# Graph network layer with edge messages, grouped attention, MLP and layer norm

A Trainium2 kernel in Tile, and a series of changes to it. Each change is traced through the code, then its result is given.

The kernel walks 128 blocks of 1,024 edges: it gathers source rows into `xs`, multiplies edge features by `we` into `pe` banks, forms relu messages in place, and sums them per node window with one-hot matmuls in `group_sums` and `edge_place`, which add into the chunk's `xT`. Between the edge steps a `Work` object emits pieces of the attention and dense generators for 16 chunks of 512 nodes. TensorE follows the code's order over the whole edge loop, and the Vector and Scalar engines follow it until block `NV`. Tiles come from tagged pools with few slots (`pe` two, `at` four, most node tags one), and a slot passes on only after every access of its earlier tile; semaphores for data are inserted by the framework. If the destination windows prove too wide at run time, a general path under `tc.If(wide > 0)` recomputes the result.

## The inputs

The reference program's inputs, by name, type and shape:

~~~text
x: float32 [8192, 256]
src: int32 [131072]
dst: int32 [131072]
edge_attr_64: float32 [131072, 64]
L0_gnn_w_e: float32 [64, 256]
L0_gnn_b_e: float32 [256]
L0_gnn_w1: float32 [256, 256]
L0_gnn_b1: float32 [256]
L0_gnn_w2: float32 [256, 256]
L0_gnn_b2: float32 [256]
L0_gnn_bn1_g: float32 [256]
L0_gnn_bn1_b: float32 [256]
L0_gnn_in_w: float32 [768, 256]
L0_gnn_in_b: float32 [768]
L0_gnn_out_w: float32 [256, 256]
L0_gnn_out_b: float32 [256]
L0_gnn_bn2_g: float32 [256]
L0_gnn_bn2_b: float32 [256]
L0_gnn_m_w1: float32 [256, 512]
L0_gnn_m_b1: float32 [512]
L0_gnn_m_w2: float32 [512, 256]
L0_gnn_m_b2: float32 [256]
L0_gnn_bn3_g: float32 [256]
L0_gnn_bn3_b: float32 [256]
~~~

## The kernel

This version passes the check below. Parts that the changes do not touch are left out, as marked.

~~~python
from contextlib import ExitStack
import concourse.bass as bass
import concourse.tile as tile
from concourse import mybir
from concourse.bass import ds
from concourse.masks import make_identity
from concourse._compat import with_exitstack
FP = mybir.dt.float32
I32 = mybir.dt.int32
AF = mybir.ActivationFunctionType
ALU = mybir.AluOpType
AX = mybir.AxisListType
PSUM = bass.MemoryType.PSUM
DRAM = bass.MemoryType.DRAM
PE = mybir.EngineType.PE
P = 128
N, C, E, ED, H, NPG = 8192, 256, 131072, 64, 4, 32
DH = C // H
KC = C // P
BE = 1024
NB = E // BE
NH = 4
WN = P // NH
TJ = BE // NH // P
TB = NH * TJ
QR = 32
EQ = P // QR
NPB = N // NB
WB = 160
WL = 48
CH = 512
NCH = N // CH
BPC = NB // NCH
TN = CH // P
GT = P // NPG
NX = 20
BUFS = 6
RUN = 3
FETCHED = [44, 54, 64, 76, 86, 98]
FROM = 26
ND = 2
NV = 24
TAIL = 104
SPLIT = 122
AGG_ROWS = N + 2 * P
AHEAD = 10.0
LATE = 12.0
TAIL_LATE = 9.9
STARTS = [4.8, 7.5, 13.2, 17.0, 20.5]
TE = 1
RS = 1.0 / (1.0 + 1e-5) ** 0.5
LN_EPS = 1e-5
REST = -1.0
PAUSE = -2.0
AFTER = -3.0
def slack(b):
    p = min(max(0.5, b / NB), (b + 1) / NB) if b < NB // 2 else max(min(0.5, (b + 1) / NB), b / NB)
    return min(WL, -8 * (-(2 + 2 * WL * (p * (1 - p)) ** 0.5) // 8))
SLACK = [int(slack(b)) for b in range(NB)]
def first_node(b):
    return b * NPB - SLACK[b]
def window(b):
    return NPB + 2 * SLACK[b]
VECS = ["b1", "b2", "bn1_g", "bn1_b", "in_b", "out_b", "bn2_g", "bn2_b", "m_b1", "m_b2", "bn3_g", "bn3_b"]
@with_exitstack
def gnn_kernel(ctx: ExitStack, tc: tile.TileContext, x, src, dst, edge_attr, w, out):
    nc = tc.nc
    const = ctx.enter_context(tc.tile_pool(name="const", bufs=1))
    dram = ctx.enter_context(tc.tile_pool(name="dram", bufs=1, space=DRAM))
    srcd = const.tile([P, ND * NH, TJ], I32, name="srcd")
# ... lines 71 to 76 left out
    ident = const.tile([P, P], FP, name="ident")
    make_identity(nc, ident)
    iota_n = const.tile([P, WB], FP, name="iota_n")
    nc.gpsimd.iota(iota_n, pattern=[[1, WB]], base=0, channel_multiplier=0, allow_small_or_imprecise_dtypes=True)
    iota_p = const.tile([P, 1], FP, name="iota_p")
    nc.gpsimd.iota(iota_p, pattern=[[0, 1]], base=0, channel_multiplier=1, allow_small_or_imprecise_dtypes=True)
    eps_t = const.tile([P, 1], FP, name="eps_t")
    nc.vector.memset(eps_t, LN_EPS)
    sel = const.tile([P, P], FP, name="sel")
    nc.vector.memset(sel, 0.0)
    for h in range(2):
        nc.vector.memset(sel[h * ED : h * ED + 1, :], 1.0)
    xb = dram.tile([N, C], FP, name="xb")
    agg = dram.tile([AGG_ROWS, C], FP, name="agg")
    srci = const.tile([P, NB, TB], I32, name="srci")
    rel = const.tile([P, NB, TB], FP, name="rel")
    wrow = const.tile([P, NB], FP, name="wrow")
    width = const.tile([1, 1], I32, name="width")
    we = const.tile([P, C], FP, name="we")
    be = const.tile([P, C], FP, name="be")
    w1 = const.tile([P, KC, C], FP, name="w1")
    w2 = const.tile([P, KC, C], FP, name="w2")
    mw1 = const.tile([P, KC, 2 * C], FP, name="mw1")
    mw2 = const.tile([P, 2 * KC, C], FP, name="mw2")
    inT = const.tile([P, KC, 3 * C], FP, name="inT")
    outT = const.tile([P, KC, C], FP, name="outT")
    nrows = sum(w[v].shape[0] // P for v in VECS)
    vec = const.tile([P, nrows], FP, name="vec")
# ... lines 105 to 110 left out
    def v_(name, i=0, n=1):
        return vec[:, col[name][0] + i : col[name][0] + i + n]
    bd = const.tile([P, TN, H, GT, NPG], FP, name="bd")
    s1 = const.tile([P, KC], FP, name="s1")
    s2 = const.tile([P, KC], FP, name="s2")
    s3 = const.tile([P, KC], FP, name="s3")
    s12 = const.tile([P, KC], FP, name="s12")
    cA = const.tile([P, KC], FP, name="cA")
    c3 = const.tile([P, KC], FP, name="c3")
    diag = const.tile([P, KC, P], FP, name="diag")
    c3row = const.tile([P, C], FP, name="c3row")
    fast = ExitStack()
    epool = fast.enter_context(tc.tile_pool(name="edge", bufs=1))
    npool = fast.enter_context(tc.tile_pool(name="node", bufs=1))
    pps = fast.enter_context(tc.tile_pool(name="fast_ps", bufs=1, space=PSUM))
    def bank():
        return pps.tile([P, CH], FP, name="at", tag="at", bufs=4)
    def bank2():
        return pps.tile([P, 2, CH], FP, name="pe", tag="pe", bufs=2)
    xs_of, fetches, marks, mark_at, setup = {}, [], [], [0.0, 0], [True]
    def mark(ps, ins):
        if marks and marks[-1][1] is ps.tensor:
            marks.pop()
        marks.append([mark_at[0], ps.tensor, ins])
    def matmul(ps, *args, **kw):
        mark(ps, nc.tensor.matmul(ps, *args, **kw).ins)
    def turn(ps, *args):
        ins = nc.tensor.transpose(ps, *args).ins
        if setup[0]:
            mark(ps, ins)
    def begin(t, spread=0.0):
        new = marks[mark_at[1] :]
        for i, m in enumerate(new):
            m[0] += spread * (i + 1) / len(new)
        mark_at[:] = [t, len(marks)]
    def hold_fetches():
        i = 0
        former = None
        for n, fetch in fetches:
            if former:
                tc.add_manual_dep(
# ... lines 152 to 157 left out
            if i:
                tc.add_manual_dep(
# ... lines 160 to 162 left out
    def gather(b):
        xs = epool.tile([P, NH, TJ, C], FP, name="xs", tag="xs", bufs=BUFS)
        for h in range(NH):
            for j in range(TJ):
                if b in FETCHED and h * TJ + j == TB - 1:
                    continue
                idx = srcd[:, b * NH + h, j : j + 1] if b < ND else srci[:, b, h * TJ + j : h * TJ + j + 1]
                fetches.append((
                    b * TB + h * TJ + j,
                    nc.gpsimd.indirect_dma_start(
                        out=xs[:, h, j, :],
                        out_offset=None,
                        in_=x if b < NX else xb[:, :],
                        in_offset=bass.IndirectOffsetOnAxis(ap=idx, axis=0),
                    ).ins,
                ))
        xs_of[b] = xs
    last_src = const.tile([P, P], I32, name="last_src")
    xf_of = {}
    def row_stream():
        for b in FETCHED:
            xf = xf_of[b] = epool.tile([P, C], FP, name="xf", tag="xf", bufs=2)
            for r in range(QR):
                _, rows = nc.values_load_multi_w_load_instructions(
                    last_src[b : b + 1, r * EQ : (r + 1) * EQ], engines=[mybir.EngineType.SP], min_val=0, max_val=N - 1,
                    skip_runtime_bounds_check_because="src holds rows of x, as for the gathers",
                )
                for m, row in enumerate(rows):
                    nc.sync.dma_start(xf[m * QR + r : m * QR + r + 1, :], xb[ds(row, 1), :])
                yield
    rows_to_come = row_stream()
    quota = [0]
    def fetch_rows(b):
        quota[0] += RUN if b >= FROM else 0
    def some_rows():
        if quota[0]:
            quota[0] -= 1
            next(rows_to_come, None)
    ea_of = {}
    def load_edges(b):
        ea = ea_of[b] = epool.tile([P, QR + NH * EQ * ED], FP, name="ea", tag="ea", bufs=4)
        for j in range(TJ):
            for i in range(ED // QR):
                p0, c0 = j * ED + i * QR, (1 - i) * QR
                nc.sync.dma_start(
                    ea[p0 : p0 + QR, c0 : c0 + NH * EQ * ED].rearrange("r (g d) -> r g d", g=NH),
                    edge_attr[b * BE : (b + 1) * BE, :].rearrange("(g j r m) d -> j r g (m d)", j=TJ, r=QR, m=EQ)[j],
                )
    gather(0)
    gather(1)
    eaT_of, spots = {}, []
    def between():
        for do in spots:
            do()
    def edge_transpose(b):
        ea = ea_of.pop(b)
        eaT = eaT_of[b] = epool.tile([P, NH * EQ, QR], FP, name="eaT", tag="eaT", bufs=2)
        nc.vector.transpose(eaT, ea[:, QR:].rearrange("p (g d) -> p g d", d=ED)[:, :, :QR])
    pe_of, msg_of, oh_of, pw_of, newest = {}, {}, {}, {}, {}
    def edge_products(b, pairs=range(0, NH, 2)):
        eaT = eaT_of[b].rearrange("p (h m) r -> p h (m r)", h=NH)
        for h in pairs:
            pe = bank2().rearrange("p i (u c) -> p i u c", u=2)
            half = [slice(i * ED, (i + 1) * ED) for i in range(2)]
            if b < NX:
                for i, rows in enumerate(half):
                    matmul(
                        pe[:, i], sel[rows, :], be[rows, None, :].to_broadcast([ED, 2, C]), start=True, stop=False, skip_group_check=True
                    )
            for u in range(2):
                for i, rows in enumerate(half):
                    matmul(
                        pe[:, i, u, :], eaT[rows, h + u], we[rows, :], start=(b >= NX), stop=True, skip_group_check=True
                    )
            pe_of[b, h] = pe
    loaded = [3]
    def next_edges(b):
        if b < NB:
            edge_transpose(b)
        ahead = 2 + (b >= 24) + (b >= 26)
        while loaded[0] < min(b + ahead, NB - 1):
            loaded[0] += 1
            load_edges(loaded[0])
        fetch_rows(b - 2)
    def edge_messages(b, pairs=range(0, NH, 2), of_pair=range(2)):
        xs = xs_of[b]
        if b not in msg_of:
            msg_of[b] = xs
        msg = msg_of[b]
        n = 2 if b < NB - 1 else 1
        for h in pairs:
            pe = pe_of[b, h]
            for u in of_pair[::n]:
                hs = slice(h + u, h + u + n)
                if h + u + n == NH and b in FETCHED:
                    for us, js, rows in (
                        (slice(0, 2), slice(0, TJ - 1), xs[:, h:]), (slice(0, 1), slice(TJ - 1, TJ), xs[:, h:]),
                        (slice(1, 2), slice(TJ - 1, TJ), xf_of[b]),
                    ):
                        rows = rows[:, None, None, :] if rows is xf_of[b] else rows[:, us, js].rearrange("p u i c -> p i u c")
                        nc.vector.tensor_add(
                            msg[:, h:][:, us, js].rearrange("p u i c -> p i u c"), pe[:, js, us, :], rows
                        )
                    nc.scalar.activation(msg[:, hs], msg[:, hs], AF.Relu)
                    continue
                for js in [slice(0, TJ)] if n == 2 or h + u < NH - 1 else [slice(j, j + 1) for j in range(TJ)]:
                    nc.vector.tensor_add(
                        msg[:, hs, js].rearrange("p u i c -> p i u c"), pe[:, js, u : u + n, :],
                        xs[:, hs, js].rearrange("p u i c -> p i u c"),
                    )
                    nc.scalar.activation(msg[:, hs, js], msg[:, hs, js], AF.Relu)
        between()
    def edge_hot(b):
        oh = oh_of[b] = epool.tile([P, TB, WN], FP, name="oh", tag="oh", bufs=2)
        for t0 in range(0, TB, TB // 2):
            ts = slice(t0, t0 + TB // 2)
            nc.vector.tensor_tensor(
                oh[:, ts],
                iota_n[:, None, :WN].to_broadcast([P, TB // 2, WN]),
                rel[:, b, ts, None].to_broadcast([P, TB // 2, WN]),
                ALU.is_equal,
            )
    def group_sums(pw, i, b, turns):
        for h, j in turns:
            matmul(
                pw[h * WN : (h + 1) * WN, i, :], oh_of[b][:, h * TJ + j, :], msg_of[b][:, h, j, :],
                start=(j == 0), stop=(j == TJ - 1), skip_group_check=True,
            )
    def some_sums(b, turns):
        if b not in pw_of:
            pw_of[b] = pps.tile([P, 2, C], FP, name="pw", tag="at", bufs=4)
        group_sums(pw_of[b], 0, b, turns)
    def pair_sums(i, blocks):
        if not i:
            pw_of[blocks[0]] = pps.tile([P, 2, C], FP, name="pw", tag="at", bufs=4)
        group_sums(pw_of[blocks[0]], i, blocks[i], [(h, j) for j in range(TJ) for h in range(NH)])
    def edge_sums(blocks):
        n = len(blocks)
        pw = pw_of.pop(blocks[0], None)
        if pw is None:
            pw = pps.tile([P, 2, C], FP, name="pw", tag="at", bufs=4)
            for i, b in enumerate(blocks):
                group_sums(pw, i, b, [(h, j) for j in range(TJ) for h in range(NH)])
        ws = epool.tile([P, 2, C], FP, name="ws", tag="ws", bufs=2)
        newest["ws"] = nc.scalar.copy(ws[:, :n], pw[:, :n]).ins
        oh2 = epool.tile([P, 2, WB], FP, name="oh2", tag="oh2")
        for i, b in enumerate(blocks):
            wn = window(b)
            nc.vector.tensor_scalar(oh2[:, i, :wn], iota_n[:, :wn], wrow[:, b : b + 1], None, ALU.is_equal)
        return blocks, ws, oh2
    def edge_place(blocks, ws, oh2):
        l2 = pps.tile([P, KC, C], FP, name="l2", tag="at", bufs=4)
        last = len(blocks) - 1
        n = first_node(blocks[0])
        for i, b in enumerate(blocks):
            at, wn = first_node(b) - n, window(b)
            for k in range(KC):
                matmul(
                    l2[:, k, at : at + wn], ws[:, i, k * P : (k + 1) * P], oh2[:, i, :wn],
                    start=(i == 0 and k == 0), stop=(i == last), skip_group_check=True,
                )
        end = max(first_node(b) + window(b) for b in blocks)
        for c in range(max(n, 0) // CH, (min(end, N) - 1) // CH + 1):
            assert chunk[c]["v"]
            a, z = max(n, c * CH), min(end, (c + 1) * CH)
            xT = chunk[c]["xT"][:, :, a - c * CH : z - c * CH]
            newest["xT"] = nc.vector.tensor_add(xT, l2[:, :, a - n : z - n], xT).ins
    chunk = [{} for _ in range(NCH)]
    stated = [True]
    def load_nodes(n0, st, pool):
        xn = st["xn"] = pool.tile([P, TN, C], FP, name="xn", tag="xn", bufs=4)
        nc.sync.dma_start(xn, x[ds(n0, CH), :].rearrange("(t p) c -> p t c", p=P))
    with tc.tile_pool(name="setup", bufs=1) as sp:
        srci_r = npool.tile([P, BE], I32, name="srci_r", tag="y")
        nc.sync.dma_start(srci_r, src.rearrange("(s e) -> s e", s=NB))
        load_edges(0)
        dsti_r = npool.tile([P, BE], I32, name="dsti_r", tag="h1")
        for h in range(2):
            nc.sync.dma_start(we[h * ED : (h + 1) * ED, :], w["w_e"])
        load_edges(1)
        nc.sync.dma_start(be, w["b_e"][None, :].to_broadcast([P, C]))
        nc.sync.dma_start(dsti_r, dst.rearrange("(s e) -> s e", s=NB))
        nc.sync.dma_start(last_src, src.rearrange("(s e) -> s e", s=NB)[:, BE - P :])
        in_r = npool.tile([P, 3 * KC, C], FP, name="in_r", tag="m1")
        out_r = npool.tile([P, KC, C], FP, name="out_r", tag="vn")
        vec_r = npool.tile([nrows, P], FP, name="vec_r", tag="pr")
# ... lines 349 to 351 left out
        nc.sync.dma_start(in_r, w["in_w"].rearrange("(o p) c -> p o c", p=P))
        load_nodes(0, chunk[0], npool)
        nc.sync.dma_start(out_r, w["out_w"].rearrange("(o p) c -> p o c", p=P))
        load_nodes(CH, chunk[1], npool)
        srcf = npool.tile([P, NH * TJ, EQ, QR], FP, name="srcf", tag="zT")
        nc.vector.tensor_copy(srcf, srci_r.rearrange("s (t r m) -> s t m r", r=QR, m=EQ))
        for h in range(NH):
            ps = bank()[:, : TJ * NB].rearrange("p (j s) -> p j s", j=TJ)
            for j in range(TJ):
                nc.tensor.transpose(ps[:, j, :], srcf[:, h * TJ + j].rearrange("s m r -> s (m r)"), ident)
            nc.vector.tensor_copy(srci[:, :, h * TJ : (h + 1) * TJ].rearrange("p s j -> p j s"), ps)
        for b in range(2):
            edge_transpose(b)
            load_edges(b + 2)
        begin(STARTS[0])
        edge_products(0, (0,))
        begin(STARTS[1])
        edge_products(0, (2,))
        next_edges(2)
        edge_messages(0)
        nc.vector.memset(bd, 0.0)
        def turned(rows, cols, no):
            for o in range(0, no, 2):
                ps = bank().rearrange("p (k n) -> p k n", k=KC)
                for i in range(2):
                    for k in range(KC):
                        turn(ps[:, k, i * P : (i + 1) * P], rows[:, o + i, k * P : (k + 1) * P], ident)
                nc.scalar.copy(cols[:, :, o * P : (o + 2) * P], ps)
        begin(STARTS[2])
# ... lines 381 to 384 left out
        for s, g in ((s1, "bn1_g"), (s2, "bn2_g"), (s3, "bn3_g")):
            nc.vector.tensor_scalar(s, v_(g, 0, KC), RS, None, ALU.mult)
        nc.vector.tensor_add(s12, s1, s2)
        t1 = sp.tile([P, KC], FP, name="t1")
        t2 = sp.tile([P, KC], FP, name="t2")
# ... lines 390 to 394 left out
        t3 = sp.tile([P, KC], FP, name="t3")
# ... lines 396 to 398 left out
        dstf = npool.tile([P, NH * TJ, EQ, QR], FP, name="dstf", tag="oT")
        nc.vector.tensor_copy(dstf, dsti_r.rearrange("s (t r m) -> s t m r", r=QR, m=EQ))
        dst3 = dstf.rearrange("s (h j) m r -> s h (j m r)", j=TJ)
        lo = sp.tile([P, NH], FP, name="lo")
        hi = sp.tile([P, NH], FP, name="hi")
# ... lines 404 to 415 left out
        base = sp.tile([P, 1], FP, name="base")
        top = sp.tile([P, 1], FP, name="top")
        wide_by = sp.tile([P, 1], FP, name="wide_by")
# ... lines 419 to 429 left out
        over = sp.tile([P, 3, NH], FP, name="over")
# ... lines 431 to 435 left out
        worst = sp.tile([P, 1], FP, name="worst")
        nc.vector.tensor_reduce(worst, over.rearrange("p a h -> p (a h)"), AX.X, ALU.max)
        lo2 = npool.tile([P, NH, WN], FP, name="lo2", tag="qk")
        nc.vector.tensor_copy(lo2, lo[:, :, None].to_broadcast([P, NH, WN]))
        iota_w = sp.tile([P, 1], FP, name="iota_w")
        nc.vector.tensor_copy(iota_w, iota_p)
        for h in range(1, NH):
            step = sp.tile([P, 1], FP, name="step", tag="step", bufs=2)
# ... lines 444 to 450 left out
        widthf = sp.tile([1, 1], FP, name="widthf")
# ... lines 452 to 454 left out
    def attention_front(n0, st, pool, bank):
# ... lines 456 to 459 left out
        xT = st["xT"] = pool.tile([P, KC, CH], FP, name="xT", tag="xT", bufs=4)
        hA = st["hA"] = pool.tile([P, KC, CH], FP, name="hA", tag="hA", bufs=4)
# ... lines 462 to 470 left out
        qk = st["qk"] = pool.tile([P, 2 * KC, CH], FP, name="qk", tag="qk")
# ... lines 472 to 480 left out
    def attention_back(st, pool, bank, bank2):
        xT, hA, qk = st["xT"], st["hA"], st["qk"]
        vn = pool.tile([P, TN, C], FP, name="vn", tag="vn")
# ... lines 484 to 497 left out
        pr = pool.tile([P, TN, H, NPG], FP, name="pr", tag="pr")
# ... lines 499 to 518 left out
        mx = pool.tile([P, TN * H], FP, name="mx", tag="mx")
# ... lines 520 to 525 left out
        sm = pool.tile([P, TN * H], FP, name="sm", tag="sm")
# ... lines 527 to 534 left out
        oT = pool.tile([P, KC, CH], FP, name="oT", tag="oT")
# ... lines 536 to 560 left out
    def dense(n0, st, pool, bank, a=0, z=CH, own=("h1", "m1", "zT", "y", "")):
# ... lines 562 to 567 left out
        tT, hA = st["xT"][:, :, cs], st["hA"][:, :, cs]
        def layer(wt, nk, o, act):
            ps = bank()[:, :w]
            for k in range(nk):
                matmul(
                    ps, wt[:, k, o * P : (o + 1) * P], act[:, k, :], start=(k == 0), stop=(k == nk - 1)
                )
            return ps
        h1 = pool.tile([P, KC, w], FP, name="h1", tag=own[0])
# ... lines 577 to 579 left out
        for o in range(KC):
            newest["dense"] = nc.vector.scalar_tensor_tensor(
                hA[:, o, :], layer(w2, KC, o, h1), s1[:, o : o + 1], hA[:, o, :], op0=ALU.mult, op1=ALU.add
            ).ins
            yield 1.7 * part
        m1 = pool.tile([P, 2 * KC, w], FP, name="m1", tag=own[1])
        for o in range(2 * KC):
            newest["relu"] = nc.scalar.activation(m1[:, o, :], layer(mw1, KC, o, hA), AF.Relu, bias=v_("m_b1", o)).ins
            yield 1.7 * part
        zT = pool.tile([P, KC, w], FP, name="zT", tag=own[2])
        for o in range(KC):
            nc.scalar.activation(
                zT[:, o, :], hA[:, o, :], AF.Identity, scale=s3[:, o : o + 1], bias=c3[:, o : o + 1]
            )
        y = pool.tile([P, nt, C], FP, name="y", tag=own[3])
        st6 = pool.tile([P, TN, 6], FP, name="st", tag="st" + own[4])
        mv = pool.tile([P, TN, 2], FP, name="mv", tag="mv" + own[4])
        for o in range(KC):
            newest["dense"] = nc.vector.tensor_add(zT[:, o, :], layer(mw2, 2 * KC, o, m1), zT[:, o, :]).ins
            yield 3.4 * part
        for t2 in range(0, nt, 2):
            n2 = min(2, nt - t2)
            ps = bank()[:, : n2 * C].rearrange("p (t c) -> p t c", t=n2)
            for t, wt in tiles[t2 : t2 + n2]:
                for k in range(KC):
                    nc.tensor.transpose(
                        ps[:wt, t - t2, k * P : (k + 1) * P], zT[:, k, t * P : t * P + wt], ident
                    )
            for wt, ts in groups:
                lo, hi = max(ts.start, t2), min(ts.stop, t2 + n2)
                if lo < hi:
                    nc.vector.tensor_add(y[:wt, lo:hi, :], ps[:wt, lo - t2 : hi - t2, :], xr[:wt, lo:hi, :])
        for t, wt in tiles:
            nc.vector.bn_stats(st6[:wt, t, :], y[:wt, t, :])
            nc.vector.bn_aggr(mv[:wt, t, :], st6[:wt, t, :])
        rstd = pool.tile([P, TN], FP, name="rstd", tag="rstd" + own[4])
        for wt, ts in groups:
            nc.scalar.activation(rstd[:wt, ts], mv[:wt, ts, 1], AF.Sqrt, bias=eps_t[:wt])
        st["dense"] = z == CH
        yield 0.9 * part
        for wt, ts in groups:
            nc.vector.reciprocal(rstd[:wt, ts], rstd[:wt, ts])
        for t, wt in tiles:
            nc.vector.tensor_scalar(
                y[:wt, t, :], y[:wt, t, :], mv[:wt, t, 0:1], rstd[:wt, t : t + 1], ALU.subtract, ALU.mult
            )
        for wt, ts in groups:
            n = wt * (ts.stop - ts.start)
            nc.sync.dma_start(
                out[ds(n0 + a + ts.start * P, n), :].rearrange("(t p) c -> p t c", p=wt), y[:wt, ts, :]
            )
        yield 0.0
    def dense_rows(n0, st, pool, bank, a, own=("h1", "m1", "zT", "y", ""), ahead=False):
# ... lines 633 to 635 left out
        y = pool.tile([P, C], FP, name="y", tag=own[3])
        st6 = pool.tile([P, 6], FP, name="st", tag="st" + own[4])
        mv = pool.tile([P, 2], FP, name="mv", tag="mv" + own[4])
        rstd = pool.tile([P, 1], FP, name="rstd", tag="rstd" + own[4])
        xc = pool.tile([P, C], FP, name="xc", tag=own[2])
        nc.vector.tensor_add(xc, st["xn"][:, a // P, :], c3row)
        def sum_of_x():
            ps = bank()[:, :C]
            nc.tensor.matmul(ps, ident, xc, start=True, stop=False, skip_group_check=True)
            return ps
        def layer(wt, nk, outs, act):
            ps = [bank()[:, :P] for _ in outs]
            for k in range(nk):
                for i, o in enumerate(outs):
                    nc.tensor.matmul(
                        ps[i], wt[:, k, o * P : (o + 1) * P], act[:, k, :], start=(k == 0), stop=(k == nk - 1)
                    )
            return zip(outs, ps)
# ... lines 654 to 656 left out
        h1 = pool.tile([P, KC, P], FP, name="h1", tag=own[0])
# ... lines 658 to 666 left out
        m1 = pool.tile([P, 2 * KC, P], FP, name="m1", tag=own[1])
# ... lines 668 to 695 left out
    steps = [[("m1", 0, 2), ("y", 2, 1)], [("h1", 3, 1), ("zT", 4, 1)], [("m1", 5, 2), ("y", 7, 1)],
             [("h1", 8, 1), ("zT", 9, 1)], [("m1", 10, 2), ("y", 12, 1)], [("h1", 13, 1), ("zT", 14, 1)],
             [("y", 15, 1)]]
    def rows(ap, c, n):
        return ap[c * CH : (c + n) * CH, :].rearrange("(p t) c -> p t c", p=P)
    def copy_load(i):
        for tag, c, n in steps[i] if i < len(steps) else []:
            xp = xp_of[c] = npool.tile([P, n * TN, C], FP, name="xp", tag=tag)
            nc.sync.dma_start(xp, rows(x, c, n))
    def copy_stream(i):
        for _, c, n in steps[i] if 0 <= i < len(steps) else []:
            xp = xp_of[c]
            for r in range(n * TN):
                nc.vector.tensor_add(xp[:, r, :], xp[:, r, :], be)
                if r == n * TN - 1:
                    nc.sync.dma_start(rows(xb, c, n), xp)
                    xp_of.pop(c)
                yield
    copying = [iter(())]
    def copy_some(n=1):
        for _ in range(n):
            next(copying[0], None)
    class Work:
        def __init__(self, n):
            self.streams = [[] for _ in range(n)]
            self.rest, self.turn, self.owed = [0] * n, 0, 0.0
            self.at, self.placed_at = [0.0] * n, 0.0
            self.after, self.told = [0] * n, 0
        def add(self, stream, ready, gen):
            self.streams[stream].append((ready, gen))
        def may(self, i):
            s = self.streams[i]
            return s and not self.rest[i] and self.told >= self.after[i] and s[0][0]()
        def run(self, us):
            self.owed += us
            n = len(self.streams)
            self.rest = [max(r - 1, 0) for r in self.rest]
            while self.owed > 0:
                turns = [i % n for i in range(self.turn, self.turn + n)]
                i = next((i for i in turns if self.may(i)), None)
                if i is None:
                    break
                t = next(self.streams[i][0][1], None)
                if t is None:
                    self.streams[i].pop(0)
                elif t in (REST, PAUSE):
                    self.rest[i] = 2 if t == REST else 1
                elif t == AFTER:
                    self.after[i] = self.told + 1
                else:
                    self.owed -= t
                    self.turn = (i + 1) % n
                    if t > 0:
                        between()
            self.owed = min(self.owed, 2.0)
# ... lines 751 to 766 left out
        def finish(self):
            while any(self.streams):
                self.run(1e9)
    DENSE, FRONT, BACK, DENSE2 = range(4)
    work = Work(4)
    PER = 4.9
    PER_X = 4.2
    OTHER = ("vn", "qk", "oT", "pr", "o")
    placed = -1
    with tc.manual_schedule(engines={PE}):
        def last_of(c, z=CH):
            return max(b for b in range(NB) if first_node(b) < c * CH + z)
        def summed(c, z=CH):
            last = last_of(c, z)
            return lambda: placed >= last and chunk[c].get("done") and not xp_of and b > 2
        for c in range(NCH):
            st, before, same = chunk[c], chunk[c - 1], chunk[c - 4]
            front = attention_front(c * CH, st, npool, bank)
            if c < 2:
                next(front)
            work.add(
                FRONT,
                lambda c=c, b=before, s=same: (c < 1 or b.get("scores"))
                and (c < 4 or s.get("dense")),
                front,
            )
            work.add(BACK, lambda s=st: s.get("front"), attention_back(st, npool, bank, bank2))
            if c < NCH - 2:
                work.add(DENSE, summed(c), dense(c * CH, st, npool, bank))
        setup[0] = False
        def banks_of_last():
            one = bank2()
            yield one[:, 0]
            yield bank()
            yield bank()
            two = bank2()
            yield bank()
            yield two[:, 0]
            yield two[:, 1]
            yield one[:, 1]
            yield bank()
            yield bank()
# ... lines 809 to 812 left out
        ):
            own = [OTHER] if i == DENSE2 else []
            if c < NCH - 1:
                d = dense(c * CH, chunk[c], npool, bank, a, z, *own)
            elif z < CH:
                d = dense_rows(c * CH, chunk[c], npool, bank, a, *own)
            else:
                d = last_part = dense_rows(c * CH, chunk[c], npool, lambda: next(last_banks), a, ahead=True)
            ready = summed(c, z)
            if i == DENSE2:
                ready = lambda r=ready: r() and chunk[NCH - 1].get("done")
            work.add(i, ready, d)
        spots.append(copy_some)
        spots.append(some_rows)
        early = ExitStack()
        early.enter_context(tc.manual_schedule(engines={mybir.EngineType.DVE, mybir.EngineType.Activation}))
        sums, waiting = None, []
        b = 0
        while b < TAIL:
            if b == NV:
                early.close()
                stated[0] = False
            blocks, per = range(b, b + 2), 2 * (PER_X if b < NX else PER)
            begin(10.035 * b + max(LATE, min(22.0 + (b > 8) * 3, 46.0 - b)), 20.07 if b else 0.0)
            copying[0] = copy_stream(b // 2 - 1)
            for i in blocks:
                if i + 2 < NB:
                    gather(i + 2)
                if 4 <= i < 8:
                    wt, name = ((w1, "w1"), (w2, "w2"), (mw1, "m_w1"), (mw2, "m_w2"))[i - 4]
                    nc.sync.dma_start(wt, w[name].rearrange("(k p) m -> p k m", p=P))
            if b == 12:
                ps = bank()[:, : 2 * C].rearrange("p (i c) -> p i c", i=2)
                for i, cols in enumerate((s3, c3)):
                    for k in range(KC):
                        nc.tensor.transpose(
                            ps[:, i, k * P : (k + 1) * P], cols[:, k : k + 1].to_broadcast([P, P]), ident
                        )
                nc.vector.tensor_mul(mw2, mw2, ps[:, 0, None, :].to_broadcast([P, 2 * KC, C]))
                nc.vector.tensor_copy(c3row, ps[:, 1, :])
                for k in range(KC):
                    nc.vector.tensor_scalar(diag[:, k], ident, s3[:, k : k + 1], None, ALU.mult)
            if stated[0]:
                for h in range(0, NH, 2) if b else ():
                    edge_products(b, (h,))
                    edge_messages(b, (h,))
                work.told += bool(b)
                if waiting:
                    pair_sums(0, waiting)
                if b:
                    next_edges(b + 2)
                if waiting:
                    pair_sums(1, waiting)
                    sums = edge_sums(waiting)
                waiting = list(blocks)
                edge_hot(b)
                edge_products(b + 1)
                edge_messages(b + 1)
                work.told += 1
                next_edges(b + 3)
                copy_some(2)
                edge_hot(b + 1)
                work.run(0.3 * per)
                copy_some(2)
                copy_load(b // 2)
                if sums:
                    edge_place(*sums)
                    placed, sums = sums[0][-1], None
                for share in (0.1, 0.4, 0.2):
                    work.run(share * per)
            else:
                pair_sums(0, waiting)
                edge_products(b)
                pair_sums(1, waiting)
                sums = edge_sums(waiting)
                waiting = list(blocks)
                edge_messages(b)
                next_edges(b + 2)
                work.run(0.35 * per)
                edge_hot(b + 1)
                work.run(0.05 * per)
                edge_products(b + 1)
                work.run(0.12 * per)
                edge_messages(b + 1)
                next_edges(b + 3)
                edge_place(*sums)
                placed, sums = sums[0][-1], None
                work.run(0.03 * per)
                edge_hot(b)
                work.run(0.45 * per)
            copy_some(4 * TN)
            b += 2
        came = [8.7 + 10.035 * (i + 1) for i in range(NB)]
        t, l, s = came[b - 2] + 20, b - 2, b - 2
        p, m = [b, 0], [b, 0]
        added = dict((i, came[i] + 2.0) for i in range(b))
        half, summed_at, bank_free = {}, {}, t
        last_sums = [(h, j) for h in range(NH) for j in range(TJ)]
        work.at = [t] * len(work.streams)
        begin(0.0, 20.07)
        def onward(at):
            last = 0 if at[0] < SPLIT else NH - 1 if at is m and at[0] == NB - 1 else 1
            at[:] = [at[0] + 1, 0] if at[1] == last else [at[0], at[1] + 1]
        while l < NB:
# ... lines 917 to 927 left out
            elif p[0] < NB and (p[0] - 1, p[1]) < tuple(m):
                times[2] = half.get((p[0] - 1, p[1]), added[p[0] - 1])
            if (m[0], m[1] // 2 if m[0] == NB - 1 else m[1]) < tuple(p):
                times[3] = came[m[0]]
# ... lines 932 to 987 left out
    with tc.If(wide > 0):
        with tc.tile_pool(name="gen", bufs=1) as pool, tc.tile_pool(name="gen_ps", bufs=1, space=PSUM) as ps_pool:
            iota_g = pool.tile([P, P], FP, name="iota_g")
            nc.vector.tensor_copy(iota_g, iota_n[:, :P])
            before = pool.tile([P, P], FP, name="before")
            nc.vector.tensor_scalar(before, iota_g, iota_p, None, ALU.is_lt)
            spare = pool.tile([P, 1], FP, name="spare")
            nc.vector.tensor_scalar(spare, iota_p, float(AGG_ROWS - P), None, ALU.add)
            zeros = pool.tile([P, C], FP, name="zeros")
# ... lines 997 to 1000 left out
            with tc.For_i(0, E, P * TE) as e0:
                ea = pool.tile([P, TE, ED], FP, name="gea")
                nc.sync.dma_start(ea, edge_attr[ds(e0, P * TE), :].rearrange("(p j) d -> p j d", j=TE))
                si = pool.tile([P, TE], I32, name="gsi")
                nc.sync.dma_start(si, src[ds(e0, P * TE)].rearrange("(p j) -> p j", j=TE))
                di = pool.tile([P, TE], I32, name="gdi")
                nc.sync.dma_start(di, dst[ds(e0, P * TE)].rearrange("(p j) -> p j", j=TE))
                df = pool.tile([P, TE], FP, name="gdf")
                nc.vector.tensor_copy(df, di)
                xs = pool.tile([P, TE, C], FP, name="gxs")
# ... lines 1011 to 1017 left out
                for j in range(TE):
                    tp = ps_pool.tile([ED, P], FP, name="gtp", bufs=1)
                    nc.tensor.transpose(tp, ea[:, j, :], ident)
                    et = pool.tile([ED, P], FP, name="get", bufs=2)
                    nc.scalar.copy(et, tp)
                    pe = ps_pool.tile([P, C], FP, name="gpe", bufs=2)
                    nc.tensor.matmul(pe, et, we[:ED, :], start=True, stop=True)
                    msg = pool.tile([P, C], FP, name="gmsg", bufs=2)
# ... lines 1026 to 1028 left out
                    pt = ps_pool.tile([P, P], FP, name="gpt", bufs=1)
                    nc.tensor.transpose(pt, d.to_broadcast([P, P]), ident)
                    same = pool.tile([P, P], FP, name="gsame", bufs=2)
                    nc.vector.tensor_scalar(same, pt, d, None, ALU.is_equal)
                    pw = ps_pool.tile([P, C], FP, name="gpw", bufs=2)
                    nc.tensor.matmul(pw, same, msg, start=True, stop=True)
                    ws = pool.tile([P, C], FP, name="gws", bufs=2)
                    nc.vector.tensor_copy(ws, pw)
                    dup = pool.tile([P, 4], FP, name="gdup", bufs=2)
                    scr = pool.tile([P, P], FP, name="gscr", bufs=2)
# ... lines 1039 to 1044 left out
                    wi = pool.tile([P, 1], I32, name="gwi", bufs=2)
# ... lines 1046 to 1053 left out
        with tc.tile_pool(name="gfin", bufs=1) as pool, tc.tile_pool(name="gfin_ps", bufs=1, space=PSUM) as ps_pool:
            def gbank():
                return ps_pool.tile([P, CH], FP, name="gat", tag="gat", bufs=4)
            def gbank2():
                return ps_pool.tile([P, 2, CH], FP, name="gat2", tag="gat2", bufs=2)
            with tc.For_i(0, N, CH) as n0:
# ... lines 1060 to 1064 left out
                tn = pool.tile([P, TN, C], FP, name="tn")
# ... lines 1066 to 1073 left out
_WEIGHTS = ["w_e", "b_e", "w1", "b1", "w2", "b2", "bn1_g", "bn1_b", "in_w", "in_b", "out_w", "out_b",
            "bn2_g", "bn2_b", "m_w1", "m_b1", "m_w2", "m_b2", "bn3_g", "bn3_b"]
_INS = ["x", "src", "dst", "edge_attr_64"] + [f"L0_gnn_{n}" for n in _WEIGHTS]
def kernel(**inputs):
# ... lines 1078 to 1082 left out
    for name in _INS:
        a = _np.ascontiguousarray(inputs[name])
        arrays[f"in_{name}_dram"] = a
        args[name] = nc.dram_tensor(
            f"in_{name}_dram", a.shape, mybir.dt.from_np(a.dtype), kind="ExternalInput"
        ).ap()
    out = nc.dram_tensor("out_0_dram", (N, C), FP, kind="ExternalOutput").ap()
# ... lines 1090 to 1097 left out
~~~

## The check

Each version is built for the chip and then run in the instruction-level simulator with its race detector on. The run must end, and the outputs must be finite and agree with the reference within bounds. A version can fail by a data race (a PSUM bank conflict among them), a semaphore race, a deadlock, NaN or inf, wrong values, a read of memory that it has not written, or a refusal by the build. The simulator fills memory that was never written with NaN and refuses most reads of bytes that still belong to an earlier tile. Tile gives a tile its slot at its first write; tiles of one tag take their slots in the order in which the code first writes them, while other ready work may be reordered; a deadlock over slots is found when the kernel is built.

## Change 1, to the kernel above

~~~diff
--- before.py
+++ after.py
@@ -881,8 +881,11 @@
                 for share in (0.1, 0.4, 0.2):
                     work.run(share * per)
             else:
+                edge_products(b, (0,))
                 pair_sums(0, waiting)
-                edge_products(b)
+                work.run(0.2 * per)
+                edge_messages(b, (0,))
+                edge_products(b, (2,))
                 pair_sums(1, waiting)
                 sums = edge_sums(waiting)
                 waiting = list(blocks)
~~~

In the branch for blocks from `NV` on, the change splits block `b`'s edge products into two pairs, with extra `work.run` and an `edge_messages(b, (0,))` between them. Two things are to be checked: whether `bank2()` tiles drawn inside that `work.run` can always get a `pe` slot, and whether each pair's `pe_of` is added to `msg_of[b]` exactly once before `pair_sums` reads it.

`pe` has `bufs=2`. Both tiles of block `b - 1` have their reader, `edge_messages`, in the trip before, so pair 0 takes one slot and one is left for a `bank2()` tile inside `work.run(0.2 * per)`. A slot passes on only after its earlier tile's accessors, so the wait for it moves a matmul in time and changes no number.

The added `edge_messages(b, (0,))` is followed by the unchanged `edge_messages(b)`, whose default `pairs=range(0, NH, 2)` is 0 and 2. Because `msg_of[b] = xs`, the sum is formed in place. The first call leaves relu(pe + xs), with the gathered rows as xs, in positions h = 0 and 1. The second call reads those same bytes as `xs` and stores relu(pe + relu(pe + xs)). Pair 2 is added once.

The one-hot sums read the tile after both calls: `pair_sums` does so in the next trip, and block 102, the last one, is summed after the loop. Pair 0 is 2 × `TJ` × `P` = 512 of the 1,024 edges, in each of the 40 even blocks from 24 to 102. Their doubled products pass through `edge_place` into `xT` and on to `out`, so the nodes of these blocks get wrong values.

Verdict: it gives wrong values.

Result: the version gave wrong values.

~~~text
output 0 (8192, 256): relative error 8.402e-02 (under 2e-2 is asked for); farthest at (6158, 37): 1.5579395294189453 for 0.04899449273943901
~~~

## Change 2, to the kernel above

~~~diff
--- before.py
+++ after.py
@@ -7,6 +7,7 @@
 from concourse._compat import with_exitstack
 FP = mybir.dt.float32
 I32 = mybir.dt.int32
+BF = mybir.dt.bfloat16
 AF = mybir.ActivationFunctionType
 ALU = mybir.AluOpType
 AX = mybir.AxisListType
@@ -82,10 +83,6 @@
     nc.gpsimd.iota(iota_p, pattern=[[0, 1]], base=0, channel_multiplier=1, allow_small_or_imprecise_dtypes=True)
     eps_t = const.tile([P, 1], FP, name="eps_t")
     nc.vector.memset(eps_t, LN_EPS)
-    sel = const.tile([P, P], FP, name="sel")
-    nc.vector.memset(sel, 0.0)
-    for h in range(2):
-        nc.vector.memset(sel[h * ED : h * ED + 1, :], 1.0)
     xb = dram.tile([N, C], FP, name="xb")
     agg = dram.tile([AGG_ROWS, C], FP, name="agg")
     srci = const.tile([P, NB, TB], I32, name="srci")
@@ -210,6 +207,24 @@
                 )
     gather(0)
     gather(1)
+    split = epool.tile([P, P + C], BF, name="split", tag="xf", bufs=2)
+    sel3, be3 = split[:, :P], split[:, P:]
+    def split_bias(pool):
+        row = pool.tile([P, 1], FP, name="row")
+        nc.vector.tensor_scalar(row, iota_p, float(ED), float(-ED), ALU.is_ge, ALU.mult)
+        nc.vector.tensor_add(row, row, iota_p)
+        first = pool.tile([P, 1], FP, name="first")
+        nc.vector.tensor_scalar(first, row, 3.0, None, ALU.is_lt)
+        nc.vector.tensor_copy(sel3, first.to_broadcast([P, P]))
+        rest = npool.tile([P, C], FP, name="rest", tag="oT")
+        part = npool.tile([P, C], BF, name="part", tag="vn")
+        less = pool.tile([P, 2], FP, name="less")
+        for i in range(2):
+            nc.vector.tensor_scalar(less[:, i : i + 1], row, float(i + 1), -1.0, ALU.is_ge, ALU.mult)
+        nc.vector.tensor_copy(part, be)
+        nc.vector.scalar_tensor_tensor(rest, part, less[:, 0:1], be, op0=ALU.mult, op1=ALU.add)
+        nc.vector.tensor_copy(part, rest)
+        nc.vector.scalar_tensor_tensor(be3, part, less[:, 1:2], rest, op0=ALU.mult, op1=ALU.add)
     eaT_of, spots = {}, []
     def between():
         for do in spots:
@@ -224,15 +239,15 @@
         for h in pairs:
             pe = bank2().rearrange("p i (u c) -> p i u c", u=2)
             half = [slice(i * ED, (i + 1) * ED) for i in range(2)]
+            for u in range(2):
+                for i, rows in enumerate(half):
+                    matmul(
+                        pe[:, i, u, :], eaT[rows, h + u], we[rows, :], start=True, stop=(b >= NX), skip_group_check=True
+                    )
             if b < NX:
                 for i, rows in enumerate(half):
                     matmul(
-                        pe[:, i], sel[rows, :], be[rows, None, :].to_broadcast([ED, 2, C]), start=True, stop=False, skip_group_check=True
-                    )
-            for u in range(2):
-                for i, rows in enumerate(half):
-                    matmul(
-                        pe[:, i, u, :], eaT[rows, h + u], we[rows, :], start=(b >= NX), stop=True, skip_group_check=True
+                        pe[:, i], sel3[rows, :], be3[rows, None, :].to_broadcast([ED, 2, C]), start=False, stop=True, skip_group_check=True
                     )
             pe_of[b, h] = pe
     loaded = [3]
@@ -363,6 +378,7 @@
         for b in range(2):
             edge_transpose(b)
             load_edges(b + 2)
+        split_bias(sp)
         begin(STARTS[0])
         edge_products(0, (0,))
         begin(STARTS[1])
@@ -770,7 +786,7 @@
     DENSE, FRONT, BACK, DENSE2 = range(4)
     work = Work(4)
     PER = 4.9
-    PER_X = 4.2
+    PER_X = 5.4
     OTHER = ("vn", "qk", "oT", "pr", "o")
     placed = -1
     with tc.manual_schedule(engines={PE}):
~~~

The change replaces `sel` with a three-term bfloat16 split of `be`, adds the bias after the edge products, and raises `PER_X`. Two things are to be checked: whether both `u` halves of each `pe` bank still have their written-bits set when the `sel3` matmul accumulates, and whether `part` can take the `vn` slot from `out_r` without blocking the work that reads `out_r`.

Each `pe[:, i]` is `CH` = 512 fp32 columns, exactly one 2 KiB bank: `u` = 0 is columns 0 to 255 and `u` = 1 is 256 to 511. For `b < NX` the bank receives the `u` = 0 product with `start=True`, the `u` = 1 product with `start=True`, then the `sel3` matmul with `start=False` over all 512. By the Trainium skill's page "PSUM — Partial Sum Buffer", a starting matmul clears the written-bits of the whole bank on each 32-partition quadrant that its output touches, whichever columns it writes, and keeps the data. So the second product clears the bits of 0 to 255 and sets only 256 to 511. The `sel3` matmul adds on the upper half and overwrites the lower half with the bias alone.

`part` waits for the one `vn` slot until `out_r` is released. `turned` needs only its rows, `ident` and an `at` bank, never `be3`, so that wait closes no circle.

`edge_messages` then forms relu(x + bias) for h = 0 and 2: 512 edges in each of blocks 0 to 19 lose their edge product, and the sums of their nodes are wrong.

Verdict: it gives wrong values.

Result: the version gave wrong values.

~~~text
output 0 (8192, 256): relative error 7.736e-02 (under 2e-2 is asked for); farthest at (963, 26): -1.9562714099884033 for -0.058529287576675415
~~~

## Change 3, to the kernel above

~~~diff
--- before.py
+++ after.py
@@ -7,6 +7,7 @@
 from concourse._compat import with_exitstack
 FP = mybir.dt.float32
 I32 = mybir.dt.int32
+BF = mybir.dt.bfloat16
 AF = mybir.ActivationFunctionType
 ALU = mybir.AluOpType
 AX = mybir.AxisListType
@@ -82,10 +83,6 @@
     nc.gpsimd.iota(iota_p, pattern=[[0, 1]], base=0, channel_multiplier=1, allow_small_or_imprecise_dtypes=True)
     eps_t = const.tile([P, 1], FP, name="eps_t")
     nc.vector.memset(eps_t, LN_EPS)
-    sel = const.tile([P, P], FP, name="sel")
-    nc.vector.memset(sel, 0.0)
-    for h in range(2):
-        nc.vector.memset(sel[h * ED : h * ED + 1, :], 1.0)
     xb = dram.tile([N, C], FP, name="xb")
     agg = dram.tile([AGG_ROWS, C], FP, name="agg")
     srci = const.tile([P, NB, TB], I32, name="srci")
@@ -210,6 +207,24 @@
                 )
     gather(0)
     gather(1)
+    split = epool.tile([P, P + C], BF, name="split", tag="xf", bufs=2)
+    sel3, be3 = split[:, :P], split[:, P:]
+    def split_bias(pool):
+        row = pool.tile([P, 1], FP, name="row")
+        nc.vector.tensor_scalar(row, iota_p, float(ED), float(-ED), ALU.is_ge, ALU.mult)
+        nc.vector.tensor_add(row, row, iota_p)
+        first = pool.tile([P, 1], FP, name="first")
+        nc.vector.tensor_scalar(first, row, 3.0, None, ALU.is_lt)
+        nc.vector.tensor_copy(sel3, first.to_broadcast([P, P]))
+        rest = npool.tile([P, C], FP, name="rest", tag="oT")
+        part = npool.tile([P, C], BF, name="part", tag="vn")
+        less = pool.tile([P, 2], FP, name="less")
+        for i in range(2):
+            nc.vector.tensor_scalar(less[:, i : i + 1], row, float(i + 1), -1.0, ALU.is_ge, ALU.mult)
+        nc.vector.tensor_copy(part, be)
+        nc.vector.scalar_tensor_tensor(rest, part, less[:, 0:1], be, op0=ALU.mult, op1=ALU.add)
+        nc.vector.tensor_copy(part, rest)
+        nc.vector.scalar_tensor_tensor(be3, part, less[:, 1:2], rest, op0=ALU.mult, op1=ALU.add)
     eaT_of, spots = {}, []
     def between():
         for do in spots:
@@ -224,15 +239,15 @@
         for h in pairs:
             pe = bank2().rearrange("p i (u c) -> p i u c", u=2)
             half = [slice(i * ED, (i + 1) * ED) for i in range(2)]
+            for u in range(2):
+                for i, rows in enumerate(half):
+                    matmul(
+                        pe[:, i, u, :], eaT[rows, h + u], we[rows, :], start=(b >= NX or u == 0), stop=(b >= NX), skip_group_check=True
+                    )
             if b < NX:
                 for i, rows in enumerate(half):
                     matmul(
-                        pe[:, i], sel[rows, :], be[rows, None, :].to_broadcast([ED, 2, C]), start=True, stop=False, skip_group_check=True
-                    )
-            for u in range(2):
-                for i, rows in enumerate(half):
-                    matmul(
-                        pe[:, i, u, :], eaT[rows, h + u], we[rows, :], start=(b >= NX), stop=True, skip_group_check=True
+                        pe[:, i], sel3[rows, :], be3[rows, None, :].to_broadcast([ED, 2, C]), start=False, stop=True, skip_group_check=True
                     )
             pe_of[b, h] = pe
     loaded = [3]
@@ -363,6 +378,7 @@
         for b in range(2):
             edge_transpose(b)
             load_edges(b + 2)
+        split_bias(sp)
         begin(STARTS[0])
         edge_products(0, (0,))
         begin(STARTS[1])
@@ -770,7 +786,7 @@
     DENSE, FRONT, BACK, DENSE2 = range(4)
     work = Work(4)
     PER = 4.9
-    PER_X = 4.2
+    PER_X = 5.4
     OTHER = ("vn", "qk", "oT", "pr", "o")
     placed = -1
     with tc.manual_schedule(engines={PE}):
~~~

The change moves the bias after the edge products as a three-term bfloat16 split, with `start` set only at `u == 0` for blocks below `NX`. Two things are to be checked: whether `part` and `split` get their `vn` and `xf` slots without a circular wait, and whether the `u == 1` product overwrites its half of `pe` and the `sel3` matmul adds to both halves.

`npool` has `bufs=1`, and the DMA into `out_r` is the earlier write of tag `vn`, so `nc.vector.tensor_copy(part, be)` waits for the readers of `out_r`. `turned` needs only its rows, `ident` and an `at` bank. TensorE's order is fixed only from `tc.manual_schedule(engines={PE})`, after the setup, so those transposes can precede a `sel3` matmul still waiting for `be3`. `split` takes one of two `xf` slots and block 44 the other; the tile for 54 needs the slot of `split`, last read by block 19, while `fetch_rows` grants quota only from `FROM` = 26. `PER_X` lengthens runs during which no edge `pe` or `at` tile is live.

Per bank, the `u` = 0 product starts: it clears all 512 written-bits and sets columns 0 to 255. The `u` = 1 product has `start=False` and finds clear bits on 256 to 511, so it overwrites and sets them. `sel3` then finds every bit set and adds to both halves. Its ones lie in rows 0 to 2 and 64 to 66, where `be3` holds the three bfloat16 terms of `be`.

Verdict: it passes the check.

Result: the version passed the check.
